# A change to a kernel

A Trainium2 kernel in raw Bass. Each change is traced through the code before it is run; then its result is given, and at the end why.

## The inputs

The reference program's inputs, by name, type and shape:

~~~text
L0_attn_x: float32 [4, 512, 128]
L0_attn_norm_w: float32 [128]
L0_attn_Wq: float32 [128, 128]
L0_attn_Wk: float32 [128, 128]
L0_attn_Wv: float32 [128, 128]
L0_attn_Wbeta: float32 [8, 128]
L0_attn_bbeta: float32 [8]
L0_attn_Wig: float32 [8, 128]
L0_attn_big: float32 [8]
L0_attn_Wog: float32 [8, 128]
L0_attn_bog: float32 [8]
L0_attn_Wout: float32 [128, 128]
L0_attn_bout: float32 [128]
L0_ffn_weight: float32 [128, 128]
L0_ffn_aux_weight1: float32 [128, 128]
L0_ffn_aux_weight2: float32 [128, 128]
L0_ffn_bias: float32 [128]
L1_attn_weight: float32 [2048, 128]
L1_ffn_router_w: float32 [128, 8]
L1_ffn_router_b: float32 [8]
L1_ffn_w1: float32 [8, 128, 512]
L1_ffn_b1: float32 [8, 512]
L1_ffn_w2: float32 [8, 512, 128]
L1_ffn_b2: float32 [8, 128]
L1_ffn_game_emb: float32 [8, 128]
L2_attn_w_qkv: float32 [128, 384]
L2_attn_wo: float32 [128, 128]
L2_attn_lambda_q1: float32 [8]
L2_attn_lambda_q2: float32 [8]
L2_attn_lambda_k1: float32 [8]
L2_attn_lambda_k2: float32 [8]
L2_attn_norm_w: float32 [16, 8]
L2_ffn_router_w: float32 [8, 128]
L2_ffn_w1: float32 [8, 128, 512]
L2_ffn_w2: float32 [8, 512, 128]
L3_attn_Wq: float32 [128, 128]
L3_attn_Wk: float32 [128, 128]
L3_attn_Wv: float32 [128, 128]
L3_attn_norm_w: float32 [8, 16]
L3_attn_Wo: float32 [128, 128]
L3_attn_bo: float32 [128]
L3_attn_diff_weight: float32 []
L3_ffn_gate_w: float32 [128, 8]
L3_ffn_w1: float32 [8, 128, 64]
L3_ffn_w2: float32 [8, 64, 128]
L3_ffn_w3: float32 [8, 128, 64]
~~~

## The kernel

This version passes the check below. Parts that the changes do not touch are left out, as marked.

~~~python
from contextlib import ExitStack
import numpy as np
import concourse.bass as bass
from concourse import mybir
F32 = mybir.dt.float32
BF16 = mybir.dt.bfloat16
ALU = mybir.AluOpType
ACT = mybir.ActivationFunctionType
AX = mybir.AxisListType.X
P = 128
B, L, C = 4, 512, 128
NT = B * L // P
TB = L // P
# ... lines 14 to 24 left out
        self.sem = ctx.enter_context(nc.semaphore(name))
# ... lines 26 to 41 left out
def split_masks(width, dims):
    slots = P // width
    m = np.zeros((P, 4 + 2 * slots), np.float32)
    for s in range(slots):
# ... lines 46 to 52 left out
        m[s * width + 6 * dims:s * width + 6 * dims + 2, 4 + slots + s] = 1.0
    return m
def stack_weights(wq, wk, width, dims):
    slots = P // width
    out = np.zeros((C, 8, 2, P), wq.dtype)
    for s in range(8 * slots):
        for c in range(len(PARTS)):
            r = s % slots * width + c * dims
            for side, w in ((0, wq), (1, wk)):
                out[:, s // slots, side, r:r + dims] = w[:, s * dims:(s + 1) * dims]
# ... lines 63 to 99 left out
class Kernel:
# ... lines 101 to 103 left out
        sb = self.sb
        self.X = sb("X", [P, NT, C])
# ... lines 106 to 113 left out
        self.banks = [self.psum[:, i, :] for i in range(8)]
# ... lines 115 to 118 left out
    def sb(self, name, shape, dt=F32, ctx=None):
        return (ctx or self.ctx).enter_context(self.nc.sbuf_tensor(name, shape, dt))
# ... lines 121 to 148 left out
        nc, X, N, nT, rs, mv = self.nc, self.X, self.N, self.nT, self.rs, self.mv
# ... lines 150 to 204 left out
        first = wload.start == 0
# ... lines 206 to 220 left out
        w, banks, X, y = self.f0w, self.banks, self.X, self.f0y
# ... lines 222 to 263 left out
    def gla(self):
        nc, a, X, nT, banks, psum = self.nc, self.a, self.X, self.nT, self.banks, self.psum
        stage = ExitStack()
        def sb(name, shape, dt=F32):
            return self.sb(f"g_{name}", shape, dt, stage)
# ... lines 269 to 323 left out
        S = {n: self.semaphore_of(f"gla_{n}") for n in names + loop_names}
        with nc.Block() as block:
# ... lines 326 to 354 left out
            def _(dve):
# ... lines 356 to 377 left out
                dve.tensor_reduce(MD[:], Z[:, 0, :, 0:NH0], AX, ALU.add)
# ... lines 379 to 522 left out
    def route(self, kind, weights, bias, counted):
# ... lines 524 to 526 left out
        shifted = self.semaphore_of("route_shifted")
# ... lines 528 to 532 left out
        with nc.Block() as block:
# ... lines 534 to 539 left out
            def _(pe):
                for t in range(NT):
                    last = pe.matmul(self.banks[0][:, t * E:(t + 1) * E], nT[:, t * P:(t + 1) * P], weights,
# ... lines 543 to 545 left out
            def _(act):
                if kind != 1:
                    act.wait_ge(shifted.sem, shifted.at(1))
                    act.activation(rt[:, 1], rt[:, 0], ACT.Exp).then_inc(powered.sem, 1)
            @block.vector
            def _(dve):
# ... lines 552 to 554 left out
                def best_of(values, into):
                    col = best[:, :, 0]
                    ch.link(dve.tensor_reduce(col, values, AX, ALU.max))
                    ch.link(dve.tensor_tensor(tie, values, over(col), ALU.is_equal))
                    ch.link(dve.tensor_tensor(tie, tie, self.prefer[:].unsqueeze(1).broadcast_to(s3), ALU.mult))
                    ch.link(dve.tensor_reduce(col, tie, AX, ALU.max))
# ... lines 561 to 566 left out
                else:
                    ch.link(dve.tensor_reduce(best[:, :, 1], logits, AX, ALU.max))
                    dve.tensor_tensor(v, logits, over(best[:, :, 1]), ALU.subtract).then_inc(shifted.sem, 1)
                    dve.wait_ge(powered.sem, powered.at(1))
                    ch.link(dve.tensor_reduce(best[:, :, 1], e, AX, ALU.add))
# ... lines 572 to 579 left out
                    else:
                        ch.link(dve.tensor_tensor(first, first, e, ALU.mult))
                        ch.link(dve.tensor_reduce(best[:, :, 3], first, AX, ALU.add))
# ... lines 583 to 588 left out
        if kind != 1:
            shifted.passed(1)
            powered.passed(1)
    def moe(self, kind):
        nc, a, X, nT, cw, banks = self.nc, self.a, self.X, self.nT, self.cw, self.banks
# ... lines 594 to 615 left out
        S = {n: self.semaphore_of(f"moe_{n}") for n in names}
        self.route(kind, self.router[kind][:], self.rbias[:] if kind == 1 else None, [S["y"]])
        w1, w2 = a[f"w1_{kind}"], a[f"w2_{kind}"]
        H, one = self.mh, kind == 1
# ... lines 620 to 624 left out
        with nc.Block() as block:
            @block.sync
            def _(sp):
                def expert(i, p, e):
                    sp.dma_start(self.mw1[:, p, :], w1[bass.ds(e, 1)].rearrange("e p n -> p (e n)")
                                 ).then_inc(S[f"weights{p}"].sem, 16)
                    sp.dma_start(self.mw2[:, p].rearrange("p a b -> p (a b)"),
                                 w2[bass.ds(e, 1)].rearrange("e p n -> p (e n)")).then_inc(S[f"weights{p}"].sem, 16)
# ... lines 633 to 639 left out
            def _(pe):
# ... lines 641 to 658 left out
                def expert(i, p):
                    pe.wait_ge(S[f"weights{p}"].sem, i * 32 + S[f"weights{p}"].at(32))
                    if one:
# ... lines 662 to 675 left out
            def _(act):
                act.preload_act_table(ACT.Gelu)
                with act.Fori(0, E // 2) as i:
                    for p in range(2):
                        e = i * 2 + p
                        if one:
                            act.wait_ge(S["bias"].sem, e + S["bias"].at(1))
                        for u in range(U):
# ... lines 684 to 686 left out
                            for it in range(IT):
                                act.wait_ge(S["up"].sem, n * IT + S["up"].at(it + 1))
                                act.activation(H[:, u % 2, it, :], banks[it], ACT.Gelu,
                                               bias=self.b1e[:, p, it:it + 1] if one else 0.0
                                               ).then_inc(S["gelu"].sem, 1)
            @block.vector
            def _(dve):
                with dve.Fori(0, E // 2) as i:
                    ch = Chain(dve, S["step"], i * 2 * U)
                    for p in range(2):
                        e = i * 2 + p
                        if one:
# ... lines 699 to 703 left out
                        for u in range(U):
# ... lines 705 to 707 left out
                            if one:
# ... lines 709 to 718 left out
        for p in range(2):
            S[f"weights{p}"].passed(32 * E // 2)
# ... lines 721 to 724 left out
        if one:
# ... lines 726 to 729 left out
        nc, a, X, nT, cw, banks = self.nc, self.a, self.X, self.nT, self.cw, self.banks
# ... lines 731 to 750 left out
        S = {n: self.semaphore_of(f"f3_{n}") for n in names}
# ... lines 752 to 769 left out
                        t = i * 2 + p
                        pe.wait_ge(S["tile"].sem, t + S["tile"].at(1))
                        pe.wait_ge(S["z"].sem, t + S["z"].at(0))
                        for s in range(2):
                            last = pe.matmul(banks[s], n_[:, p, :], self.f3w[:, s, :], start=True, stop=True)
                        last.then_inc(S["proj"].sem, 1)
                        pe.wait_ge(S["h"].sem, t + S["h"].at(1))
                        for it in range(IT):
                            last = pe.transpose(banks[2 + p][:, it * P:(it + 1) * P], h[:, p, it * P:(it + 1) * P], self.ident[:])
                        last.then_inc(S["turned"].sem, 1)
                        pe.wait_ge(S["hT"].sem, t + S["hT"].at(1))
                        pe.wait_ge(S["x"].sem, t + S["x"].at(0))
                        for it in range(IT):
                            last = pe.matmul(banks[4][:, 0:P], hT[:, p, it * P:(it + 1) * P], self.f3d[:, it, :],
                                             start=(it == 0), stop=(it == IT - 1))
                        last.then_inc(S["out"].sem, 1)
            @block.scalar
            def _(act):
                act.preload_act_table(ACT.Tanh)
                with act.Fori(0, M) as i:
                    for p in range(2):
                        t = i * 2 + p
                        act.wait_ge(S["z"].sem, t + S["z"].at(1))
                        act.activation(th[:, p, :], z[:, p, 0, :], ACT.Tanh, scale=0.5).then_inc(S["tanh"].sem, 1)
                        act.wait_ge(S["turned"].sem, t + S["turned"].at(1))
                        act.activation(hT[:, p, :], banks[2 + p], ACT.Copy).then_inc(S["hT"].sem, 1)
            @block.vector
            def _(dve):
                with dve.Fori(0, M) as i:
                    ch = Chain(dve, S["step"], i * 2)
                    for p in range(2):
                        t = i * 2 + p
                        dve.wait_ge(S["proj"].sem, t + S["proj"].at(1))
                        for s in range(2):
                            last = dve.tensor_tensor(v(z[:, p, s, :]), v(banks[s]), scores(t), ALU.mult)
                        last.then_inc(S["z"].sem, 1)
                        dve.wait_ge(S["tanh"].sem, t + S["tanh"].at(1))
                        ch.link(dve.scalar_tensor_tensor(out=th[:, p, :], in0=th[:, p, :], scalar=1.0, in1=z[:, p, 0, :],
                                                         op0=ALU.add, op1=ALU.mult))
                        dve.scalar_tensor_tensor(out=h[:, p, :], in0=th[:, p, :], scalar=0.25, in1=z[:, p, 1, :],
                                                 op0=ALU.mult, op1=ALU.mult).then_inc(S["h"].sem, 1)
                        dve.wait_ge(S["out"].sem, t + S["out"].at(1))
                        xt = X[:, bass.ds(t, 1), :].rearrange("p o c -> p (o c)")
                        dve.tensor_tensor(xt, banks[4][:, 0:P], xt, ALU.add).then_inc(S["x"].sem, 1)
        for x in S.values():
            x.passed(NT)
    def attention(self, kind):
        nc, a, X, N, nT, psum, banks = self.nc, self.a, self.X, self.N, self.nT, self.psum, self.banks
        width, dims = {1: (64, 8), 2: (32, 4), 3: (64, 8)}[kind]
        slots = P // width
        T = slots * TB
        GROUPS = 8
        GC = C // GROUPS
        heads_g = {1: 2, 2: 2, 3: 1}[kind]
        DV = C // (GROUPS * heads_g)
        peaks = kind != 1
        stage = ExitStack()
        def sb(name, shape, dt=F32):
            return self.sb(f"{name}_{kind}", shape, dt, stage)
        WS = sb("WS", [P, GROUPS, 2 * P])
        masks = sb("masks", [P, 4 + 2 * slots])
        wst = sb("wst", [P, 2 * P])
        HIGH = sb("HIGH", [P, 2, L], BF16)
        REST = sb("REST", [P, 2, L])
        LOW = sb("LOW", [P, 2, L], BF16)
        KS = sb("KS", [P, L], BF16)
        QS = sb("QS", [P, B, L], BF16)
        KM = sb("KM", [P, B, slots, L], BF16)
        EX = sb("EX", [P, 2, slots, TB, L])
        aload = self.semaphore_of("at_load")
        aux = [(WS[:].rearrange("p g n -> p (g n)"), f"ws{kind}"), (masks[:], f"masks{kind}")]
        if kind == 1:
            WL = sb("WL", [P, NH1 * P])
            aux.append((WL[:], "wl1"))
            OT = sb("OT", [P, 2, L])
            SUMS = sb("SUMS", [P, 2, slots, TB])
            INV = sb("INV", [P, 2, slots, TB])
        else:
            V = sb("V", [P, NT, C])
            ON = sb("ON", [P, NT, C])
# ... lines 850 to 856 stand in the diff
            WV = sb("WV", [P, C])
            WO = sb("WO", [P, C])
            NW = sb("NW", [P, C])
            MIX = sb("MIX", [P, 4])
            aux += [(WV[:], f"wv{kind}"), (WO[:], f"wo{kind}"), (NW[:], f"nw{kind}")]
            if kind == 2:
                LAM = sb("LAM", [P, 4, 8])
                LSC = sb("LSC", [P, 2, 8])
                LD = sb("LD", [P, 2])
                aux.append((LAM[:].rearrange("p a b -> p (a b)"), "lam"))
                SEL = self.ident
            else:
                BO = sb("BO", [P, C])
                SEL = sb("SEL", [P, 2 * 32])
                aux += [(BO[:], "bo"), (SEL[:], "sel3"), (MIX[:, 0:1], "dw")]
        names = ("proj high rest low stack masked peak reduced negated placed shifted score exp value taken "
                 "gathered joined weights vstage step pstep vproj vready fixed").split()
        S = {n: self.semaphore_of(f"at_{n}") for n in names}
        def load(sp):
            for dst, name in aux:
                sp.dma_start(dst, a[name]).then_inc(aload.sem, 16)
            sp.wait_ge(aload.sem, aload.at(16 * len(aux)))
        self.normalise(sync=load)
        aload.passed(16 * len(aux))
        if kind != 1:
            with nc.Block() as block:
                @block.tensor
                def _(pe):
                    for b in range(B):
                        for j in range(TB):
                            t = b * TB + j
                            last = pe.matmul(banks[b][:, j * P:(j + 1) * P], nT[:, t * P:(t + 1) * P], WV[:],
                                             start=True, stop=True)
                        last.then_inc(S["vproj"].sem, 1)
                @block.scalar
                def _(act):
                    for b in range(B):
                        act.wait_ge(S["vproj"].sem, S["vproj"].at(b + 1))
                        act.activation(V[:, b * TB:(b + 1) * TB, :].rearrange("p t c -> p (t c)"), banks[b], ACT.Copy)
                    if kind == 2:
                        act.wait_ge(S["fixed"].sem, S["fixed"].at(1))
                        act.activation(LD[:], LD[:], ACT.Exp).then_inc(S["vready"].sem, 1)
                @block.vector
                def _(dve):
                    ch = Chain(dve, S["step"])
                    dve.memset(NM[:], 0.0)
                    dve.memset(VST[:], 0.0)
                    if kind == 2:
                        ch.link(dve.tensor_tensor(LSC[:], LAM[:, 0:2], LAM[:, 2:4], ALU.mult))
                        dve.tensor_reduce(LD[:], LSC[:], AX, ALU.add).then_inc(S["fixed"].sem, 1)
                        dve.wait_ge(S["vready"].sem, S["vready"].at(1))
                        ch.link(dve.tensor_tensor(MIX[:, 2:3], LD[:, 1:2], LD[:, 0:1], ALU.subtract))
                        ch.link(dve.tensor_scalar(MIX[:, 0:1], MIX[:, 2:3], -0.8, None, ALU.add))
                    else:
                        ch.link(dve.tensor_scalar(MIX[:, 1:2], MIX[:, 0:1], -1.0, 1.0, ALU.mult, ALU.add))
                        ch.link(dve.tensor_scalar(MIX[:, 0:1], MIX[:, 0:1], -1.0, None, ALU.mult))
                    ch.link(dve.memset(VST[:, :, :, :, DV:DV + 1], 1.0))
            S["vproj"].passed(B)
            if kind == 2:
                S["fixed"].passed(1)
                S["vready"].passed(1)
            S["step"].passed(4 if kind == 2 else 3)
        class Item:
            def __init__(self, G, b, off, first, last):
                self.real = not (first and b + off < 0) and not (last and b + off >= B)
# ... lines 922 to 927 stand in the diff
        def drive(eng, step, before=None):
            if before:
                before()
            for b in range(B):
                step(0, b, True, False)
            with eng.Fori(1, GROUPS - 1) as G:
                for b in range(B):
                    step(G, b, False, False)
            for b in range(B):
                step(GROUPS - 1, b, False, True)
        SCORE_BANKS, PEAK_BANKS = (5, 6, 7), (3, 4)
        def last_user(i, ring):
            return (i - ring, False) if i >= ring else (max(k for k in range(T) if k % ring == i % ring), True)
        qmat = QM if peaks else None
        with nc.Block() as block:
            @block.gpsimd
            def _(pool):
                def weights(it):
                    if not it.first:
                        pool.wait_ge(S["proj"].sem, it.count("proj", 2, 0))
                    pool.tensor_copy(wst[:], WS[:, bass.ds(it.G, 1), :].rearrange("p g n -> p (g n)")
                                     ).then_inc(S["weights"].sem, 1)
                def parts(it):
                    for s in range(2):
                        pool.wait_ge(S["rest"].sem, it.count("rest", 2, s + 1))
                        pool.tensor_tensor(LOW[:, s, :], REST[:, s, :],
                                           masks[:, 2 * s + 1:2 * s + 2].broadcast_to([P, L]), ALU.mult
                                           ).then_inc(S["low"].sem, 1)
                        pool.wait_ge(S["low"].sem, it.count("low", 2, s + 1))
                        if s == 1 and not it.first:
                            pool.wait_ge(S["masked"].sem, it.count("masked", 1, 0))
                        dst = QS[:, it.b, :] if s == 0 else KS[:]
                        pool.tensor_tensor(dst, REST[:, s, :], LOW[:, s, :], ALU.subtract).then_inc(S["stack"].sem, 1)
                def values(it):
                    if not (it.first or (it.first_b1)):
                        pool.wait_ge(S["value"].sem, it.count("value", 1, -1))
                    src = V[:, it.b * TB:(it.b + 1) * TB, bass.ds(it.G * GC, GC)]
                    pool.tensor_copy(VST[:, it.p, :, 0:heads_g, 0:DV],
# ... lines 966 to 983 stand in the diff
                def project(it, s):
                    if s == 0 and it.b == 0:
                        pe.wait_ge(S["weights"].sem, it.G + S["weights"].at(1))
                    if s == 1 or not it.first:
                        pe.wait_ge(S["rest"].sem, it.count("rest", 2, s))
                    pe.matmul(banks[0], wst[:, s * P:(s + 1) * P], nT[:, it.b * L:(it.b + 1) * L],
                              start=True, stop=True).then_inc(S["proj"].sem, 1)
                def peak(it, i):
                    j, qt = divmod(i, TB)
                    if i == 0:
                        pe.wait_ge(S["masked"].sem, it.count("masked", 1, 1))
                    tile, before = last_user(i, 2)
                    if not (before and it.first):
                        pe.wait_ge(S["reduced"].sem, it.count("reduced", T, tile + 1 - (T if before else 0)))
                    pe.matmul(banks[PEAK_BANKS[i % 2]], QS[:, it.b, qt * P:(qt + 1) * P], KM[:, it.b, j, :],
                              start=True, stop=True).then_inc(S["peak"].sem, 1)
                def place(it):
                    pe.wait_ge(S["negated"].sem, it.count("negated", 1, 1))
                    if not it.first:
                        pe.wait_ge(S["shifted"].sem, it.count("shifted", 1, 0))
                    for qt in range(TB):
                        last = pe.matmul(banks[1][:, qt * P:(qt + 1) * P], NM[:, qt, :], self.identb[:],
                                         start=True, stop=True)
                    last.then_inc(S["placed"].sem, 1)
                def score(it, i):
                    j, kt = divmod(i, TB)
                    if i == 0:
                        ready = "shifted" if peaks else "masked"
                        pe.wait_ge(S[ready].sem, it.count(ready, 1, 1))
                    tile, before = last_user(i, 3)
                    if not (before and it.first):
                        pe.wait_ge(S["exp"].sem, it.count("exp", T, tile + 1 - (T if before else 0)))
                    q = qmat[:, it.p, :] if peaks else QS[:, it.b, :]
                    pe.matmul(banks[SCORE_BANKS[i % 3]], KM[:, it.b, j, kt * P:(kt + 1) * P], q,
                              start=True, stop=True).then_inc(S["score"].sem, 1)
                def value(it, c):
                    if c == 0:
                        pe.wait_ge(S["exp"].sem, it.count("exp", T, T))
                    if kind == 1:
                        j, kt = divmod(c, TB)
                        if kt == 0 and not it.first:
                            pe.wait_ge(S["taken"].sem, it.count("taken", 2, j - 1))
                        ins = pe.matmul(banks[PEAK_BANKS[j]], N[:, it.b * TB + kt, :], EX[:, it.p, j, kt, :],
                                        start=(kt == 0), stop=(kt == TB - 1))
                        if kt == TB - 1:
                            ins.then_inc(S["value"].sem, 1)
                        return
                    if c == 0:
                        pe.wait_ge(S["vstage"].sem, it.count("vstage", 1, 1))
                        if not it.first:
                            pe.wait_ge(S["joined"].sem, it.count("joined", 1, 0))
                    if kind == 2:
                        for j in range(slots):
                            ins = pe.matmul(banks[2][32 * j:32 * j + 32, :], VST[:, it.p, c, j // 2, :],
                                            EX[:, it.p, j, c, :], start=(c == 0), stop=(c == TB - 1))
                    elif c % 2 == 1:
                        for kt in (c - 1, c):
                            for j in range(slots):
                                at = 32 * (j + 2 * (kt % 2))
                                ins = pe.matmul(banks[2][at:at + 32, :], VST[:, it.p, kt, 0, :],
                                                EX[:, it.p, j, kt, :], start=(kt < 2), stop=(kt >= 2))
                    if c == TB - 1:
                        ins.then_inc(S["value"].sem, 1)
                def gather(it, j=0):
                    if kind == 1:
                        pe.wait_ge(S["taken"].sem, it.count("taken", 2, j + 1))
                        if not it.first:
                            pe.wait_ge(S["joined"].sem, it.count("joined", 2, j - 1))
                        for qt in range(TB):
                            ins = pe.matmul(banks[1 + j][:, qt * P:(qt + 1) * P], OT[:, j, qt * P:(qt + 1) * P],
                                            WL[:, bass.ds((it.G * 2 + j) * P, P)], start=True, stop=True)
                    else:
                        pe.wait_ge(S["taken"].sem, it.count("taken", 1, 1))
                        n = SEL.shape[1]
                        for qt in range(TB):
                            ins = pe.matmul(banks[2][:, qt * n:(qt + 1) * n], OT[:, qt * P:(qt + 1) * P],
# ... lines 1060 to 1081 stand in the diff
                                if i == T - 2:
                                    gather(old, 0)
                                if i == T - 1:
                                    gather(old, 1)
                            else:
                                if (i + 1) % (T // 8) == 0 and 1 <= (i + 1) // (T // 8) <= TB:
# ... lines 1088 to 1095 stand in the diff
                    value(end, c)
                for j in range(2 if kind == 1 else 1):
                    gather(end, j)
            @block.scalar
            def _(act):
                act.preload_act_table(ACT.Exp)
                def high(it, s):
                    act.wait_ge(S["proj"].sem, it.count("proj", 2, s + 1))
                    act.activation(HIGH[:, s, :], banks[0], ACT.Copy).then_inc(S["high"].sem, 1)
                def exp(it, i):
                    j, kt = divmod(i, TB)
                    if i == 0 and not it.first and not it.second:
                        act.wait_ge(S["value"].sem, it.count("value", 2 if kind == 1 else 1, -2 if kind == 1 else -1))
                        if kind == 1:
                            act.wait_ge(S["fixed"].sem, it.count("fixed", 1, -1))
                    act.wait_ge(S["score"].sem, it.count("score", T, i + 1))
                    act.activation(EX[:, it.p, j, kt, :], banks[SCORE_BANKS[i % 3]], ACT.Exp, scale=SM_SCALE,
                                   accum_out=SUMS[:, it.p, j, kt:kt + 1] if kind == 1 else None
                                   ).then_inc(S["exp"].sem, 1)
                def take(it):
                    act.wait_ge(S["value"].sem, it.count("value", 1, 1))
                    if not it.first:
# ... lines 1118 to 1128 stand in the diff
                        if new.real and i in (0, T // 2):
                            high(new, int(i > 0))
                        if kind != 1 and old.real and i == T // 2 + 1:
                            take(old)
                drive(act, step, start)
                if kind != 1:
                    take(Item(GROUPS - 1, B - 1, 0, False, True))
            @block.vector
            def _(dve):
                st, st2 = S["step"], S["pstep"]
                def rest(it, s):
                    dve.wait_ge(S["high"].sem, it.count("high", 2, s + 1))
                    if not it.first:
                        dve.wait_ge(S["stack"].sem, it.count("stack", 2, s - 1))
                    dve.scalar_tensor_tensor(out=REST[:, s, :], in0=HIGH[:, s, :], scalar=masks[:, 2 * s:2 * s + 1],
# ... lines 1144 to 1149 stand in the diff
                    ins.then_inc(S["masked"].sem, 1)
# ... lines 1151 to 1157 stand in the diff
                    if not it.first:
# ... lines 1159 to 1167 stand in the diff
                    dve.tensor_tensor(QM[:, it.p, :], banks[1], QS[:, it.b, :], ALU.add).then_inc(S["shifted"].sem, 1)
                def take(it, j):
                    dve.wait_ge(S["value"].sem, it.count("value", 2, j + 1))
                    if not it.first:
                        dve.wait_ge(S["gathered"].sem, it.count("gathered", 2, j - 1))
                    dve.tensor_copy(OT[:, j, :], banks[PEAK_BANKS[j]]).then_inc(S["taken"].sem, 1)
                def invert(it):
                    dve.wait_ge(S["exp"].sem, it.count("exp", T, T))
                    dve.reciprocal(INV[:, it.p], SUMS[:, it.p]).then_inc(S["fixed"].sem, 1)
                def join1(it, j):
                    dve.wait_ge(S["gathered"].sem, it.count("gathered", 2, j + 1))
                    dve.wait_ge(S["fixed"].sem, it.count("fixed", 1, 1))
                    if j == 1:
                        dve.wait_ge(S["joined"].sem, it.count("joined", 2, 1))
                    for qt in range(TB):
                        t = it.b * TB + qt
                        ins = dve.scalar_tensor_tensor(out=X[:, t, :], in0=banks[1 + j][:, qt * P:(qt + 1) * P],
                                                       scalar=INV[:, it.p, j, qt:qt + 1], in1=X[:, t, :],
                                                       op0=ALU.mult, op1=ALU.add)
                    ins.then_inc(S["joined"].sem, 1)
                def join(it, base):
                    n = SEL.shape[1] // slots if kind == 2 else 32
                    O = banks[2][:, 0:TB * slots * n].rearrange("p (t s w) -> p t s w", t=TB, s=slots)
                    dve.wait_ge(S["gathered"].sem, it.count("gathered", 1, 1))
                    dve.reciprocal(INV[:], O[:, :, :, DV]).then_inc(st2.sem, 1)
                    dve.wait_ge(st2.sem, base(1))
                    odd = INV[:].rearrange("p t (h i) -> p t h i", i=2)[:, :, :, 1]
                    dve.tensor_scalar(odd, odd, MIX[:, 0:1], None, ALU.mult).then_inc(st2.sem, 1)
                    dve.wait_ge(st2.sem, base(2))
                    dve.tensor_tensor(TMP[:], O.rearrange("p t s w -> p (t s) w")[:, :, 0:DV],
                                      INV[:].rearrange("p t s -> p (t s)").unsqueeze(2).broadcast_to([P, TB * slots, DV]),
                                      ALU.mult).then_inc(st2.sem, 1)
                    dve.wait_ge(st2.sem, base(3))
                    both = TMP[:].rearrange("p (t h i) d -> p t h i d", t=TB, i=2)
                    out = ON[:, it.b * TB:(it.b + 1) * TB, bass.ds(it.G * GC, GC)]
# ... lines 1203 to 1223 stand in the diff
                            if i == TB:
                                take(old, 0)
                    if kind == 1:
                        if old.real:
                            take(old, 1)
                            join1(old, 0)
                            join1(old, 1)
                        invert(now)
                        if new.real:
                            mask(new)
                        return
                    if nxt.real:
# ... lines 1236 to 1243 stand in the diff
                end = Item(GROUPS - 1, B - 1, 0, False, True)
                if kind == 1:
                    for j in range(2):
                        take(end, j)
                    for j in range(2):
                        join1(end, j)
                else:
                    join(end, lambda k: end.count("pstep", 3, k))
        items = GROUPS * B
        for n in ("proj", "high", "rest", "low", "stack"):
            S[n].passed(2 * items)
        S["masked"].passed(items)
        S["weights"].passed(GROUPS)
        S["score"].passed(T * items)
        S["exp"].passed(T * items)
        two = 2 if kind == 1 else 1
        for n in ("value", "taken", "gathered", "joined"):
            S[n].passed(two * items)
        if kind == 1:
            S["fixed"].passed(items)
        else:
            for n in ("peak", "reduced"):
                S[n].passed(T * items)
            for n in ("negated", "placed", "shifted", "vstage", "step"):
                S[n].passed(items)
            S["pstep"].passed(3 * items)
            self.attention_out(kind, S, ON, NW, WO, MIX, BO if kind == 3 else None, EX)
        stage.close()
    def attention1(self):
        self.attention(1)
    def attention_out(self, kind, S, ON, NW, WO, MIX, BO, EX):
        nc, X, banks = self.nc, self.X, self.banks
        step, sqrt_in, sqrt_out = S["step"], S["negated"], S["placed"]
        ready, proj, turned, taken = S["shifted"], S["gathered"], S["value"], S["taken"]
        flat = EX[:].rearrange("p a s t l -> p (a s t l)")
        SQ = flat[:, 0:NT * C].rearrange("p (t c) -> p t c", t=NT)
        ONT = flat[:, NT * C:2 * NT * C]
        G = 16 if kind == 2 else 1
        W = C // G
        RM = flat[:, 2 * NT * C:2 * NT * C + 3 * NT * 16].rearrange("p (a n) -> p a n", a=3)[:, :, 0:NT * G]
        eps = 1e-6 if kind == 2 else float(np.finfo(np.float32).eps)
        with nc.Block() as block:
            @block.vector
            def _(dve):
                ch = Chain(dve, step)
                on = ON[:].rearrange("p t c -> p (t c)")
                grouped = ON[:].rearrange("p t (g w) -> p (t g) w", g=G)
                ch.link(dve.tensor_tensor(SQ, ON[:], ON[:], ALU.mult))
                ch.link(dve.tensor_reduce(RM[:, 0, :], SQ.rearrange("p t (g w) -> p (t g) w", g=G), AX, ALU.add))
                dve.tensor_scalar(RM[:, 1, :], RM[:, 0, :], 1.0 / W, eps, ALU.mult, ALU.add).then_inc(sqrt_in.sem, 1)
                dve.wait_ge(sqrt_out.sem, sqrt_out.at(1))
                ch.link(dve.reciprocal(RM[:, 1, :], RM[:, 2, :]))
                ch.link(dve.tensor_tensor(grouped, grouped, RM[:, 1, :].unsqueeze(2).broadcast_to([P, NT * G, W]),
                                          ALU.mult))
                if kind == 2:
                    for b in range(B):
                        for t in range(TB):
                            ins = dve.scalar_tensor_tensor(
                                out=ONT[:, b * L:(b + 1) * L].rearrange("p (d h t) -> p t h d", d=8, t=TB)[:, t],
                                in0=ON[:, b * TB + t, :].rearrange("p (h d) -> p h d", d=8), scalar=0.2,
                                in1=NW[:].rearrange("p (h d) -> p h d", d=8), op0=ALU.mult, op1=ALU.mult)
                        ins.then_inc(ready.sem, 1)
                else:
                    for b in range(B):
                        s = slice(b * TB, (b + 1) * TB)
                        dve.tensor_tensor(ON[:, s, :], ON[:, s, :], NW[:].unsqueeze(1).broadcast_to([P, TB, C]),
                                          ALU.mult).then_inc(ready.sem, 1)
                for b in range(B):
                    dve.wait_ge(proj.sem, proj.at(b + 1))
                    s = slice(b * TB, (b + 1) * TB)
                    y = banks[4 + b].rearrange("p (t c) -> p t c", t=TB)
                    if kind == 3:
                        ch.link(dve.tensor_tensor(SQ[:, s, :], y, BO[:].unsqueeze(1).broadcast_to([P, TB, C]), ALU.add))
                        dve.scalar_tensor_tensor(out=X[:, s, :], in0=SQ[:, s, :], scalar=MIX[:, 1:2], in1=X[:, s, :],
                                                 op0=ALU.mult, op1=ALU.add)
                    else:
                        dve.tensor_tensor(X[:, s, :], y, X[:, s, :], ALU.add)
            @block.scalar
            def _(act):
                act.wait_ge(sqrt_in.sem, sqrt_in.at(1))
# ... lines 1324 to 1355 left out
def layout(i):
# ... lines 1357 to 1359 left out
    a["f0w"] = np.stack([i["L0_ffn_weight"].T, i["L0_ffn_aux_weight1"], i["L0_ffn_aux_weight2"]], axis=1)
    a["f0bias"] = everywhere(i["L0_ffn_bias"])
    a["router1"] = i["L1_ffn_router_w"]
    a["router2"] = i["L2_ffn_router_w"].T
# ... lines 1364 to 1366 left out
    a["game"] = i["L1_ffn_game_emb"].T
# ... lines 1368 to 1379 left out
    a["ws3"] = stack_weights(i["L3_attn_Wq"].T, i["L3_attn_Wk"].T, 64, 8).reshape(C, -1)
    a["wv2"], a["wv3"] = qkv[:, 2 * C:], i["L3_attn_Wv"].T
    a["wo2"], a["wo3"] = i["L2_attn_wo"], i["L3_attn_Wo"].T
# ... lines 1383 to 1386 left out
    a["gla_w"] = np.concatenate([i[f"L0_attn_{n}"] for n in ("Wq", "Wk", "Wv", "Wbeta", "Wig", "Wog")]).T
    a["gla_nw"] = i["L0_attn_norm_w"].reshape(C, 1)
    a["gla_gb"] = everywhere(np.concatenate([i[f"L0_attn_{n}"] for n in ("bbeta", "big", "bog")]))
    a["gla_wo"], a["gla_bo"] = i["L0_attn_Wout"].T, everywhere(i["L0_attn_bout"])
# ... lines 1391 to 1402 left out
~~~

## The check

Each version is built for the chip and then run in the instruction-level simulator with its race detector on. The run must end, and the outputs must be finite and agree with the reference within bounds. A version can fail by a data race, a semaphore race, a deadlock, NaN or inf, wrong values, a read of memory that it has not written, or a refusal by the build. The simulator fills memory that was never written with NaN and refuses most reads of bytes that still belong to an earlier tile.

## Change 1, to the kernel above

~~~diff
--- before.py
+++ after.py
@@ -850,7 +850,7 @@
             VST = sb("VST", [P, 2, TB, 2, 32])
             OT = sb("OT", [P, L])
             QM = sb("QM", [P, 2, L], BF16)
-            MAXI = sb("MAXI", [P, TB, slots])
+            MAXI = sb("MAXI", [P, 2, TB, slots])
             NM = sb("NM", [P, TB, P], BF16)
             INV = sb("INV", [P, TB, slots])
             TMP = sb("TMP", [P, TB * slots, DV])
@@ -922,6 +922,7 @@
                 self.G, self.b = G + (b + off) // B, (b + off) % B
                 self.p = self.b % 2
                 self.first = first and b + off == 0
+                self.first4 = first and b + off < B
             def count(self, name, per, done):
                 v = self.G * (B * per) + (self.b * per + done + S[name].start)
                 return v
@@ -966,18 +967,22 @@
                                      src.rearrange("p t (h d) -> p t h d", h=heads_g)).then_inc(S["vstage"].sem, 1)
                 def start():
                     weights(Item(0, 0, 0, True, False))
-                    parts(Item(0, 0, 0, True, False))
-                    parts(Item(0, 1, 0, True, False))
+                    for b in range(3):
+                        parts(Item(0, b, 0, True, False))
                 def step(G, b, first, last):
-                    nxt = Item(G, b, 2, first, last)
+                    new = Item(G, b, 3, first, last)
                     if kind != 1:
                         it = Item(G, b, 0, first, last)
                         it.first_b1 = first and b <= 1
                         values(it)
-                    if nxt.real:
-                        if nxt.b == 0:
-                            weights(nxt)
-                        parts(nxt)
+                    if new.real:
+                        if new.b == 0:
+                            weights(new)
+                        if peaks and not new.first4:
+                            pool.wait_ge(S["shifted"].sem, new.count("shifted", 1, -3))
+                        if not peaks and not new.first4:
+                            pool.wait_ge(S["score"].sem, new.count("score", T, -3 * T))
+                        parts(new)
                 drive(pool, step, start)
             @block.tensor
             def _(pe):
@@ -1060,22 +1065,26 @@
                                             SEL[:], start=True, stop=True)
                     ins.then_inc(S["gathered"].sem, 1)
                 def start():
-                    zero, one = Item(0, 0, 0, True, False), Item(0, 1, 0, True, False)
-                    for it in (zero, one):
+                    begin = [Item(0, b, 0, True, False) for b in range(3)]
+                    for it in begin:
                         for s in range(2):
                             project(it, s)
                     if peaks:
-                        for i in range(T):
-                            peak(zero, i)
-                        place(zero)
+                        for it in begin[:2]:
+                            for i in range(T):
+                                peak(it, i)
+                            if it.first:
+                                place(it)
                 def step(G, b, first, last):
-                    old, now, nxt, new = (Item(G, b, o, first, last) for o in (-1, 0, 1, 2))
+                    old, now, mid, nxt, new = (Item(G, b, o, first, last) for o in (-1, 0, 1, 2, 3))
                     for i in range(T):
                         if new.real and i in (0, T // 2):
                             project(new, int(i > 0))
                         score(now, i)
                         if peaks and nxt.real:
                             peak(nxt, i)
+                        if peaks and mid.real and i == T // 4:
+                            place(mid)
                         if old.real:
                             if kind == 1:
                                 value(old, i)
@@ -1088,8 +1097,6 @@
                                     value(old, (i + 1) // (T // 8) - 1)
                                 if i == 3 * T // 4:
                                     gather(old)
-                    if peaks and nxt.real:
-                        place(nxt)
                 drive(pe, step, start)
                 end = Item(GROUPS - 1, B - 1, 0, False, True)
                 for c in range(T if kind == 1 else TB):
@@ -1118,11 +1125,11 @@
                         act.wait_ge(S["gathered"].sem, it.count("gathered", 1, 0))
                     act.activation(OT[:], banks[2], ACT.Copy).then_inc(S["taken"].sem, 1)
                 def start():
-                    for b in range(2):
+                    for b in range(3):
                         for s in range(2):
                             high(Item(0, b, 0, True, False), s)
                 def step(G, b, first, last):
-                    old, now, new = (Item(G, b, o, first, last) for o in (-1, 0, 2))
+                    old, now, new = (Item(G, b, o, first, last) for o in (-1, 0, 3))
                     now.second = first and b == 1
                     for i in range(T):
                         exp(now, i)
@@ -1144,6 +1151,8 @@
                                              in1=banks[0], op0=ALU.mult, op1=ALU.add).then_inc(S["rest"].sem, 1)
                 def mask(it):
                     dve.wait_ge(S["stack"].sem, it.count("stack", 2, 2))
+                    if not it.first4:
+                        dve.wait_ge(S["score"].sem, it.count("score", T, -3 * T))
                     for j in range(slots):
                         ins = dve.tensor_scalar(KM[:, it.b, j, :], KS[:], masks[:, 4 + j:5 + j],
                                                 masks[:, 4 + slots + j:5 + slots + j], ALU.mult, ALU.add)
@@ -1151,7 +1160,7 @@
                 def reduce(it, i):
                     j, qt = divmod(i, TB)
                     dve.wait_ge(S["peak"].sem, it.count("peak", T, i + 1))
-                    dve.tensor_reduce(MAXI[:, qt, j:j + 1], banks[PEAK_BANKS[i % 2]], AX, ALU.max
+                    dve.tensor_reduce(MAXI[:, it.p, qt, j:j + 1], banks[PEAK_BANKS[i % 2]], AX, ALU.max
                                       ).then_inc(S["reduced"].sem, 1)
                 def negate(it):
                     dve.wait_ge(S["reduced"].sem, it.count("reduced", T, T))
@@ -1159,9 +1168,9 @@
                         dve.wait_ge(S["placed"].sem, it.count("placed", 1, 0))
                     nm = NM[:].rearrange("p t (s w) -> p t s w", s=slots)
                     hi, mid = nm[:, :, :, 6 * dims], nm[:, :, :, 6 * dims + 1]
-                    dve.tensor_scalar(hi, MAXI[:], -1.0, None, ALU.mult).then_inc(st.sem, 1)
+                    dve.tensor_scalar(hi, MAXI[:, it.p], -1.0, None, ALU.mult).then_inc(st.sem, 1)
                     dve.wait_ge(st.sem, it.count("step", 1, 1))
-                    dve.scalar_tensor_tensor(out=mid, in0=MAXI[:], scalar=-1.0, in1=hi, op0=ALU.mult,
+                    dve.scalar_tensor_tensor(out=mid, in0=MAXI[:, it.p], scalar=-1.0, in1=hi, op0=ALU.mult,
                                              op1=ALU.subtract).then_inc(S["negated"].sem, 1)
                 def shift(it):
                     dve.wait_ge(S["placed"].sem, it.count("placed", 1, 1))
@@ -1203,21 +1212,25 @@
                     dve.tensor_tensor(out.rearrange("p t (h d) -> p t h d", h=heads_g), both[:, :, :, 0, :],
                                       both[:, :, :, 1, :], ALU.add).then_inc(S["joined"].sem, 1)
                 def start():
-                    zero, one = Item(0, 0, 0, True, False), Item(0, 1, 0, True, False)
-                    for it in (zero, one):
+                    begin = [Item(0, b, 0, True, False) for b in range(3)]
+                    for it in begin:
                         for s in range(2):
                             rest(it, s)
                         mask(it)
                     if peaks:
-                        for i in range(T):
-                            reduce(zero, i)
-                        negate(zero)
-                        shift(zero)
+                        for it in begin[:2]:
+                            for i in range(T):
+                                reduce(it, i)
+                            negate(it)
+                            if it.first:
+                                shift(it)
                 def step(G, b, first, last):
-                    old, now, nxt, new = (Item(G, b, o, first, last) for o in (-1, 0, 1, 2))
+                    old, now, mid, nxt, new = (Item(G, b, o, first, last) for o in (-1, 0, 1, 2, 3))
                     for i in range(T):
                         if peaks and nxt.real:
                             reduce(nxt, i)
+                        if peaks and mid.real and i == T // 4 + 1:
+                            shift(mid)
                         if new.real and i in (1, T // 2 + 1):
                             rest(new, int(i > 1))
                         if kind == 1 and old.real:
@@ -1236,8 +1249,6 @@
                         negate(nxt)
                     if new.real:
                         mask(new)
-                    if nxt.real:
-                        shift(nxt)
                     if old.real:
                         join(old, lambda k: old.count("pstep", 3, k))
                 drive(dve, step, start)
~~~

### Trace

1. Hunks in order.
- `MAXI` becomes `[P, 2, TB, slots]`.
- `Item` gains `first4 = first and b + off < B`.
- Pool: `start` prepares three items. `step` prepares offset 3 with new waits on `shifted` (kinds 2, 3) or `score` (kind 1), guarding `QS`.
- PE: `start` projects three items, peaks items 0 and 1, and places 0. `step` uses offsets -1, 0, 1 (`mid`), 2 (`nxt`), 3 (`new`), with `place(mid)` at `i == T // 4` into bank 1. The trailing `place(nxt)` is gone.
- ACT: `high` runs at offset 3, with three items in `start`.
- DVE: `mask` waits on `score` before writing `KM`. `reduce` and `negate` index `MAXI[:, it.p]`. `start` mirrors PE, `shift(mid)` sits at `i == T // 4 + 1`, and the trailing `shift(nxt)` is gone.

2. Numbering: item n = 4G + b, with 32 items. `count(name, per, done)` is n*per + done + start. T is 8 for kinds 1 and 3, and 16 for kind 2. At step n the roles are old n-1, now n, mid n+1, nxt n+2, new n+3. For `first4`, step(0,0) gives item 3, with 0+3<4 true, so no wait; step(0,1) gives item 4, false, so it waits. Starting items 0 to 2 are true. Item 4 has G=1, b=0, and its thresholds are 4-3=1 and 4T-3T=T, so no negative value arises. In the register loop G is at least 1.

3. Does `parts(new)` overwrite a live `QS`? `QS[:, it.b, :]` has four slots, so item n+3 replaces n-1. For kinds 2 and 3 the wait is `shifted` >= n, so `shift(n-1)`, the last reader, has completed. The PE peaks of n-1 precede it, because `shift` waits `placed`, `place` waits `negated`, and `negate` waits `it.count("reduced", T, T)`. For kind 1 the wait is `score` >= nT, which covers every score of n-1. Last trip: step 28 makes item 31 and waits for 28, meaning items through 27. That is the slot's former owner.

4. Does `mask(new)` overwrite a live `KM`? Item n+3 takes the slot of n-1. The wait `it.count("score", T, -3 * T)` is nT, so the scores of n-1 are complete, and its peaks were reduced earlier by DVE itself. `KS` is single: `parts` still waits `masked` >= item index before its s=1 write, and `mask` waits `stack` at 2n'+2 for its own item n'. That is closed on both sides.

5. `HIGH`, `REST`, `LOW` and bank 0 are single-staged. `project(it, s)` waits `rest` >= 2n'+s, so the previous DVE read of bank 0 and `HIGH` is over. `rest` waits `stack` >= 2n'+s-1, which is the previous use of `REST[:, s]`. These counts go by item and not by step, so the deeper lead leaves them valid.
`wst`: at b=1, `new.b == 0`. The pool's `weights(new)` waits `proj` >= 2n', and PE waits `weights` at G+1 before `project(new, 0)`. The pool posts weights before its new wait.

6. `MAXI`: do reductions of n+2 meet readers of n, which share a parity? `negate(n)` ran two steps earlier on DVE. Its completion feeds `negated`, then PE's `place(n)` and `placed`, which DVE waits on in `shift(n)`. Item n+2 is reduced later. `MAXI[:, it.p]` is [P, TB, slots], the shape of `hi` and `mid`. Every [qt, j] is written by the T reductions before `negate` reads it. The local `mid` in `negate` does not collide with the item `mid` in `step`.

7. `NM` is single. `negate(n+2)` at the end of DVE step n waits `placed` >= n+2, so `place(n+1)` in this step is done. In `start`, `negate(1)` waits `placed` >= 1, which is `place(0)`. The self-wait `it.count("step", 1, 1)` still sees one increment per negate, in item order.

8. Bank 1 and `QM`: `place(n+1)` waits `shifted` >= n+1, so the DVE read of bank 1 for item n is over. `shift(n+1)` then writes `QM[:, p]`, last read by the scores of n-1, while the scores of n are still running. Is n-1 finished? The `placed` increment belongs to a matmul issued after all of them, and the Trainium skill states that matmuls start and complete in program order. Independently, for T=8, score(n, 0), (n, 1) and (n, 2) come before `place` and wait for exp tiles 6, 7 and 5 of n-1, so the wait chain also covers it. Scores of n use the other parity.
`QS` of n+1 was waited for by DVE in `mask(n+1)`, through `stack`.

9. Start-up liveness. PE project(1,0) needs `rest` 2. DVE runs rest(0,0), rest(0,1), mask(0), and so on. mask(0) needs `stack` 2 from the pool's first parts. parts(1) at s=1 needs `masked` 1. The chain repeats to item 2, with three `high` pairs on ACT.
PE then peaks 0, and `place(0)` waits `negated` 1. DVE reduces 0, negates 0, and `shift(0)` waits `placed` 1. PE proceeds to peaks of 1 while DVE reduces 1 and negates 1. Step 0's score waits `shifted` 1, already posted.

10. A middle trip, kind 3, n=10.
- PE i=0: project(13,0) needs `rest` 26, posted in the previous step. score(10,0) needs `shifted` 11, from shift(10) in DVE step 9. peak(12,0) needs `masked` 13, from mask(12) at the end of DVE step 9.
- PE i=2: `place(11)` needs `negated` 12, from DVE step 9.
- DVE i=1: rest(13,0) waits for ACT's `high`, which follows exp(10,0).
- DVE i=3: reduce(12,3) needs PE's i=3, which is after place(11), and then shift(11) gets `placed` 12.
- PE i=4: project(13,1) needs `rest` 27, posted at DVE i=1.

Does the pool block the ring? Its step 10 `values` needs `value` 9, which is item 8 at PE step 9, then `shifted` 10 from DVE step 8. Both are earlier. DVE's closing negate(12) needs `placed` 12, mask(13) needs `score` 80, which is through item 9, and join(9) needs `gathered` 10 from PE i=6. None waits on DVE's next step. Kind 2 has T=16, so place is at 4, shift at 5 and the rests at 1 and 9: the same order.

11. Last trips: at n=30, `nxt` is not real but `mid`=31 is. `place(31)` needs `negated` 32, from step 29, and shift(31) is outside the `nxt.real` test. At n=31 both are skipped, while score(31) has `shifted` 32. Totals remain 32 for `masked`, `negated`, `placed` and `shifted`, and 32T for `peak` and `reduced`, matching the `passed` calls. Each new wait reads a semaphore incremented by one engine only.

12. Kind 1 has no peaks. score(n) needs `masked` n+1, posted three steps ahead. DVE returns after `mask(new)`, whose wait nT was met in PE step n-1. Its banks 1 to 4 are used at unchanged offsets.
`EX`, `VST`, `OT` and bank 2 also keep their offsets. `MAXI` grows by at most 64 bytes per partition.

13. No fault was found. The riskiest access is the reuse of the fourth `QS` and `KM` slot. It is closed by `new.count("shifted", 1, -3)` and `new.count("score", T, -3 * T)` on the pool, and by `it.count("score", T, -3 * T)` in `mask`. The moved `place`/`shift` pair closes through `shifted` and `placed`. The forecast is that the version passes.

Verdict before the run: it passes the check (chance of passing: 90 in 100).

### Result

The version passed the check.

## Why change 1 passed

A near version failed with a data race:

~~~text
RaceCondition: Single-core race (core 0)
WRITE(MAXI_2) without proper synchronization with prior op READ(MAXI_2) which is DVE instruction #1689, but this WRITE is only synchronized with DVE instructions through #1688.
Prior Instruction I-9094 : DVE TensorScalarPtr wait:S[at_step]>=6 out=[dt.bfloat16@NM_2_set+25:[[512, 128], [32, 16]]] in=[dt.float32@MAXI_2_set:[[16, 128], [1, 16]], -1, dt.bfloat16@NM_2_set+24:[[512, 128], [32, 16]]] op0=AluOpType.mult reverse0=False op1=AluOpType.subtract reverse1=False apply_transpose=False is_tensor_scalar_addr=False is_scalar_tensor_tensor=True is_tensor_tensor_scan=False negate_second_output=False  update:S[at_negated]++1
[cut]
~~~

From that version to this one:

~~~diff
--- before.py
+++ after.py
@@ -851,5 +851,5 @@
             OT = sb("OT", [P, L])
             QM = sb("QM", [P, 2, L], BF16)
-            MAXI = sb("MAXI", [P, TB, slots])
+            MAXI = sb("MAXI", [P, 2, TB, slots])
             NM = sb("NM", [P, TB, P], BF16)
             INV = sb("INV", [P, TB, slots])
@@ -1161,5 +1161,5 @@
                     j, qt = divmod(i, TB)
                     dve.wait_ge(S["peak"].sem, it.count("peak", T, i + 1))
-                    dve.tensor_reduce(MAXI[:, qt, j:j + 1], banks[PEAK_BANKS[i % 2]], AX, ALU.max
+                    dve.tensor_reduce(MAXI[:, it.p, qt, j:j + 1], banks[PEAK_BANKS[i % 2]], AX, ALU.max
                                       ).then_inc(S["reduced"].sem, 1)
                 def negate(it):
@@ -1169,7 +1169,7 @@
                     nm = NM[:].rearrange("p t (s w) -> p t s w", s=slots)
                     hi, mid = nm[:, :, :, 6 * dims], nm[:, :, :, 6 * dims + 1]
-                    dve.tensor_scalar(hi, MAXI[:], -1.0, None, ALU.mult).then_inc(st.sem, 1)
+                    dve.tensor_scalar(hi, MAXI[:, it.p], -1.0, None, ALU.mult).then_inc(st.sem, 1)
                     dve.wait_ge(st.sem, it.count("step", 1, 1))
-                    dve.scalar_tensor_tensor(out=mid, in0=MAXI[:], scalar=-1.0, in1=hi, op0=ALU.mult,
+                    dve.scalar_tensor_tensor(out=mid, in0=MAXI[:, it.p], scalar=-1.0, in1=hi, op0=ALU.mult,
                                              op1=ALU.subtract).then_inc(S["negated"].sem, 1)
                 def shift(it):
~~~

The easiest break is the `MAXI` reuse. `negate` ends with a `scalar_tensor_tensor` that reads `MAXI`. In the kernel before the change, `shift(nxt)` followed `negate(nxt)` and waited on `placed`. PE posts `placed` only after waiting on `negated`, so that read was complete before the next `reduce`. The change removes that trailing `shift` and puts `shift(mid)` at `i == T // 4 + 1`, after several reductions of the next item.

With a single `MAXI`, the near version races. The message names a write not ordered after the DVE read by a `TensorScalarPtr` that updates `at_negated`. Its wait `S[at_step]>=6` fits `negate` of item 1 in `start` (4 passed earlier, plus 2). The writer is likely `reduce` of item 2, tile 0. The rule comes from the message: the race detector does not take order on the DVE queue as completion, so the read needs a wait before the next write. The Trainium skill's page "VectorE: DVE Perf Modes" measures a missing order on this engine only for a read after a write, not for this write after a read.

`MAXI[:, it.p, qt, j:j + 1]` sends item 2 to the half of item 0, whose read `shift(0)` already covers through `placed`. In general, `reduce` of n+2 in step n reuses the half of n, and `shift(n)` ran in step n-1 (in `start` for n=0). `negate` reads the same half through `MAXI[:, it.p]`.

The trace in hindsight. The forecast was right. Step 6 decided it: the half used by n+2 was last read by `negate(n)`, and `shift(n)` waits on `placed` before that half is written. The recount agrees: in step 10, `shifted` 10, `score` 80 and `gathered` 10; in step 8, exp tiles 6, 7 and 5 for T=8; in step 12, 64 added bytes for kind 2. Step 13 ranks the `QS` and `KM` slots as riskiest, while the near version's run failed on `MAXI`, which step 6 had closed. The result settles, in the simulator only, the doubts over the `QS`, `KM` and `QM` waits and the liveness of the deeper lead; how a chip behaves is not run.

To carry over. When a software pipeline moves a wait later on one engine, check which earlier reads on that same engine the wait was also completing, and whether the next write to that buffer now comes before it. If it does, confirm that the new buffer parity puts a completed wait between each read and the next write of the same half.
